# Graph attention layer followed by a relational graph convolution over edges

A Trainium2 kernel in raw Bass, and a series of changes to it. Each change is traced through the code, then its result is given.

The kernel runs as a series of blocks that hand tables to each other through DRAM: normalisation and projections, an attention pass over edges, a feed-forward stage with relation messages, a second edge pass, and a final normalisation. The attention pass walks windows `v` in two slots `u`, each window holding four pairs of edge tiles. The GpSimd engine gathers rows, the tensor engine forms per-edge keys in PSUM banks 0 to 3, turns indicators in banks 4 and 5 and sums in banks 6 and 7, while the vector engine forms scores and weighted values and the scalar engine takes exponentials. Hand-overs are counting semaphores, several with a head start, and `seen(v, j, ahead)` gives the count that stands for pair `j` of window `v`. `Steps` counts an engine's own steps where one of its instructions reads what an earlier one wrote.

## The inputs

The reference program's inputs, by name, type and shape:

~~~text
x: float32 [3125, 256]
src: int32 [50000]
dst: int32 [50000]
edge_type_8: int32 [50000]
L0_gnn_Wqkv: float32 [256, 768]
L0_gnn_bqkv: float32 [768]
L0_gnn_ln_attn_g: float32 [256]
L0_gnn_ln_attn_b: float32 [256]
L0_gnn_ln_res_g: float32 [256]
L0_gnn_ln_res_b: float32 [256]
L0_gnn_W_in: float32 [256, 1024]
L0_gnn_b_in: float32 [1024]
L0_gnn_W_out: float32 [1024, 256]
L0_gnn_b_out: float32 [256]
L1_gnn_basis: float32 [4, 256, 256]
L1_gnn_comp: float32 [8, 4]
L1_gnn_loop_w: float32 [256, 256]
L1_gnn_h_bias: float32 [256]
L1_gnn_ln_gamma: float32 [256]
L1_gnn_ln_beta: float32 [256]
~~~

## The kernel

This version passes the check below. Parts that the changes do not touch are left out, as marked.

~~~python
import concourse.bass as bass
from concourse import mybir
from contextlib import ExitStack
FP32 = mybir.dt.float32
BF16 = mybir.dt.bfloat16
I32 = mybir.dt.int32
I16 = mybir.dt.int16
ALU = mybir.AluOpType
ACT = mybir.ActivationFunctionType
AX = mybir.AxisListType
RMAX = bass.bass_isa.ReduceOp.max
N, D = 3125, 256
E = 50000
H = 8
DH = D // H
FF = 4 * D
R, NB = 8, 4
EPS = 1e-5
SCALE = float(D) ** -0.5
P = 125
NBLK = N // P
CH = 5
NCH = NBLK // CH
T = 8
PAIRS = T // 2
GE = P * T
G = E // GE
WIN = 128
NWIN = -(-N // WIN)
VMAX = G * NWIN
VTAB = G * (NWIN + 1)
AWORDS = 21380
KW = D + H
AW = D + H
NPAD = N + 3 * P
TINY = 1e-37
class Steps:
    def __init__(self, eng, sem):
        self.eng, self.sem, self.n, self.base = eng, sem, 0, 0
    def did(self, ins):
        self.n += 1
        return ins.then_inc(self.sem, 1)
    def loop(self, i, per):
        self.per, self.first, self.i = per, self.n, i
        self.base = i * per
    def end(self, trips):
        assert self.n - self.first == self.per, (self.n - self.first, self.per)
        self.base = 0
        self.n = self.first + self.per * trips
    def wait(self):
        self.eng.wait_ge(self.sem, self.base + self.n)
def program(nc, x, src, dst, edge_type, Wqkv, bqkv, ga, ba, gr, br, W_in, b_in, W_out, b_out,
            basis, comp, loop_w, h_bias, gamma, beta, out):
    qv_tab = nc.dram_tensor("qv_tab", (N, 2 * D), FP32).ap()
    k_tab = nc.dram_tensor("k_tab", (NPAD, 3 * KW), BF16).ap()
    dst16 = nc.dram_tensor("dst16", (G, GE), I16).ap()
    bounds = nc.dram_tensor("bounds", (G, 2), FP32).ap()
    att = nc.dram_tensor("att", (NPAD, AW), FP32).ap()
    rel = nc.dram_tensor("rel", (NPAD, D), FP32).ap()
    h_all = nc.dram_tensor("h_all", (N * R, D), FP32).ap()
# ... lines 61 to 63 left out
    with ctx:
        def sb(name, shape, dt=FP32):
            return ctx.enter_context(nc.sbuf_tensor(name, shape, dt))
        def sem(name):
            return ctx.enter_context(nc.semaphore(name))
        ps = ctx.enter_context(nc.psum_tensor("ps", [128, 8, 512], FP32))
# ... lines 70 to 108 left out
        A = sb("arena", [128, AWORDS])
        def carve():
            at = [0]
            def cut(shape, dt=FP32, parts=128):
                n = 1
                for s in shape:
                    n *= s
                words = n if dt in (FP32, I32) else (n + 1) // 2
                v = A[0:parts, at[0]:at[0] + words]
                at[0] += words
                assert at[0] <= AWORDS, at[0]
                if dt != FP32:
                    v = v.bitcast(dt)
                if len(shape) == 1:
                    return v
                names = "abcd"[:len(shape)]
                pat = "p (%s) -> p %s" % (" ".join(names), " ".join(names))
                return v.rearrange(pat, **{c: s for c, s in zip(names[1:], shape[1:])})
# ... lines 127 to 129 left out
        with nc.Block() as block:
# ... lines 131 to 207 left out
            def _(pool):
                own = Steps(pool, sem("pre_pool"))
                nc.gpsimd.iota(wof[:, 1:VTAB + 1].rearrange("p (w g) -> p w g", g=G), pattern=[[WIN, NWIN + 1], [0, G]],
                               base=0, channel_multiplier=0).then_inc(s_const, 1)
                nc.gpsimd.iota(gof[:, :].rearrange("p (w g) -> p w g", g=G), pattern=[[0, NWIN + 1], [1, G]],
                               base=0, channel_multiplier=0).then_inc(s_const, 1)
                nc.gpsimd.iota(iotai[:, :], pattern=[[1, 128]], base=0, channel_multiplier=0).then_inc(s_const, 1)
                nc.gpsimd.iota(trips[:, :], pattern=[[0, 1]], base=0, channel_multiplier=1).then_inc(s_const, 1)
                nc.gpsimd.memset(wof[:, 0:1], 0).then_inc(s_const, 1)
                nc.gpsimd.memset(nmx[:, :], 0.0).then_inc(s_const, 1)
                nc.gpsimd.memset(zero, 0.0).then_inc(zeroed, 1)
                nc.gpsimd.memset(kst[:, :, :, D:KW], 0.0).then_inc(zeroed, 1)
                pool.wait_ge(s_w2, 16 * 10)
                for r in range(R):
                    w = wrel[:, :, r * D:(r + 1) * D]
                    own.did(nc.gpsimd.tensor_scalar(w, base[:, 0, :, :], cmpb[:, r * NB:r * NB + 1], None, ALU.mult))
                for n in range(1, NB):
                    for half in range(2):
                        relations = range(half * R // 2, (half + 1) * R // 2)
                        for r in relations:
                            own.did(nc.gpsimd.tensor_scalar(wtmp[:, r % 4, :, :], base[:, n, :, :],
                                                            cmpb[:, r * NB + n:r * NB + n + 1], None, ALU.mult))
                        own.wait()
                        for r in relations:
                            w = wrel[:, :, r * D:(r + 1) * D]
                            own.did(nc.gpsimd.tensor_tensor(w, w, wtmp[:, r % 4, :, :], ALU.add))
                        own.wait()
                own.wait()
                pool.wait_ge(nmax_in, 1)
                nc.gpsimd.partition_all_reduce(nmr[:, :], nmx[:, :], 128, RMAX).then_inc(nmax_back, 1)
# ... lines 238 to 269 left out
            def _(pe):
                pe.wait_ge(s_w, 16 * 10)
                pe.wait_ge(ident_ready, 1)
                def turn(b, j):
                    pe.wait_ge(hn_ready, b + 1)
                    for k in range(2):
                        nc.tensor.transpose(ps[:, j % 2, k * P:k * P + P], hn[:, j, k * 128:k * 128 + 128],
                                            ident[0:P, 0:P]).then_inc(hT_in_psum, 1)
                def project(b, j):
                    pe.wait_ge(hT_ready, 2 * b + 2)
                    pe.wait_ge(qkv_taken, 2 * b + (10 if j == 0 else 6 if j == 1 else 8))
                    for c, bank, n in ((0, 2 + j % 2, 2 * D), (2 * D, 4 + j % 2, D)):
                        for k in range(2):
                            last = nc.tensor.matmul(ps[0:P, bank, 0:n], hT[:, j, k, :], wq[:, k, c:c + n],
                                                    start=(k == 0), stop=(k == 1))
                    last.then_inc(qkv_ready, 1)
                with pe.Fori(0, NCH) as i:
                    for j in range(CH + 1):
                        if j < CH:
                            turn(i * CH + j, j)
                        if j >= 1:
                            project(i * CH + j - 1, j - 1)
            @block.vector
            def _(dve):
# ... lines 294 to 311 left out
                with dve.Fori(0, NCH) as i:
                    own.loop(i, 4 * CH + 2)
                    def stats(tile, st, m, r, n, done):
# ... lines 315 to 322 left out
                        own.wait()
                        nc.vector.tensor_scalar(r[:, :], m[:, :, 1], EPS, None, ALU.add).then_inc(var_ready, 1)
                        dve.wait_ge(dev_ready, 2 * i + n + 1)
                        own.did(nc.vector.reciprocal(r[:, :], r[:, :]))
                        own.wait()
                    def x_(j):
                        return xs[:, bass.ds((i * CH + j) * D, D)]
                    def h_(j):
                        return hs[:, bass.ds((i * CH + j) * D, D)]
# ... lines 332 to 335 left out
                    for j in range(CH):
                        nc.vector.tensor_scalar(hn[:, j, :], h_(j), mvb[:, j, 0:1], rsb[:, j:j + 1],
                                                ALU.subtract, ALU.mult).then_inc(hn_ready, 1)
                    for j in range(CH + 3):
                        b = i * CH + j
# ... lines 341 to 347 left out
                        if 1 <= j <= CH:
                            dve.wait_ge(kh_ready, b)
                            nc.vector.tensor_tensor(r1[:, j - 1, :], kf[:, j - 1, :], kst[:, j - 1, 0, 0:D],
                                                    ALU.subtract).then_inc(r1_ready, 1)
                            dve.wait_ge(sq_ready, 2 * b)
                            nc.vector.tensor_reduce(nrm[:, bass.ds(b - 1, 1), :].rearrange("p o h -> p (o h)"),
                                                    sq[:, j - 1, :].rearrange("p (h d) -> p h d", d=DH),
                                                    AX.X, ALU.add).then_inc(sq_used, 1)
                        if 3 <= j:
                            dve.wait_ge(km_ready, b - 2)
                            nc.vector.tensor_tensor(kst[:, j - 3, 2, 0:D], r1[:, j - 3, :], kst[:, j - 3, 1, 0:D],
                                                    ALU.subtract).then_inc(kl_ready, 1)
                own.end(NCH)
                dve.wait_ge(s_e, 48)
# ... lines 362 to 396 left out
        with nc.Block() as block:
# ... lines 398 to 416 left out
            zeros = sem("zeros_ready")
            def seen(v, j, ahead):
                return PAIRS * v + j + 1 + ahead
            SCORES_AHEAD = 4
            EXP_AHEAD = 4
            WEIGHTED_AHEAD = 4
            SUMMED_AHEAD = 8
            KEYS_AHEAD = 8
            IND_AHEAD = 4
            def trip_count(eng):
                return eng.value_load(trips[0:1, 0:1], min_val=G // 2, max_val=VMAX // 2)
            @block.sync
            def _(sp):
# ... lines 430 to 432 left out
                def store(v, u):
# ... lines 434 to 438 left out
                    w = sp.value_load(wof[0:1, bass.ds(v + 1, 1)], min_val=0, max_val=NWIN * WIN)
                    sp.dma_start(att[bass.ds(w, WIN), :], osum[:, u, :]).then_inc(att_out, 16)
                sp.dma_start(att[0:WIN, :], osum[:, 0, :]).then_inc(att_out, 16)
                def load(v, u):
                        w = sp.value_load(wof[0:1, bass.ds(v + 1, 1)], min_val=0, max_val=NWIN * WIN)
                        g = sp.value_load(gof[0:1, bass.ds(v, 1)], min_val=0, max_val=G - 1)
                        sp.wait_ge(k_ready, seen(v - 2, 3, KEYS_AHEAD))
                        sp.nop(nofuse=True)
                        sp.dma_start(kwin[:, u, :], k_tab[bass.ds(w, WIN), :]).then_inc(kwin_in[u], 16)
                        sp.wait_ge(indT_ready, v + 1)
                        sp.nop(nofuse=True)
                        sp.dma_start(drow[:, u, :], dst16[bass.ds(g, 1), :].rearrange("o e -> (o e)").partition_broadcast(128)
                                     ).then_inc(drow_in[u], 16)
# ... lines 452 to 457 left out
                store(2 * nt - 1, 1)
                sp.wait_ge(drow_in[0], 16 * nt + 16)
                sp.nop(nofuse=True)
                sp.wait_ge(att_out, 32 * nt + 32)
                sp.nop(nofuse=True)
            @block.gpsimd
            def _(pool):
                nt = trip_count(pool)
                pool.wait_ge(zeros, 1)
                with pool.Fori(0, nt) as i:
                    for u in range(2):
                        v = 2 * i + u
                        g = pool.value_load(gof[0:1, bass.ds(v, 1)], min_val=0, max_val=G - 1)
                        pool.wait_ge(k_used, seen(v - 2, 3, SCORES_AHEAD))
                        nc.gpsimd.tensor_copy(idx[:, u, :], srcs[:, bass.ds(g * T, T)]).then_inc(idx_ready, 1)
                        pool.wait_ge(idx_ready, v + 1)
                        for t in range(T):
                            if t % 2 == 0:
                                pool.wait_ge(agg_done, seen(v - 2, t // 2, SUMMED_AHEAD))
                                pool.nop(nofuse=True)
                            pool.indirect_dma_start(
                                out=rowbuf[:, u * T + t, 0:2 * D], out_offset=None, in_=qv_tab,
                                in_offset=bass.IndirectOffsetOnAxis(ap=idx[:, u, t:t + 1], axis=0)).then_inc(row_in[u * T + t], 16)
            @block.scalar
            def _(act):
                nt = trip_count(act)
                act.sem_inc(exp_done, EXP_AHEAD)
                act.sem_inc(ind_ready, IND_AHEAD)
                act.sem_inc(osum_ready, 3)
                act.wait_ge(zeros, 1)
                def take(v, u):
                    act.wait_ge(win_done, v + 2)
                    act.wait_ge(att_stored, v + 2)
                    nc.scalar.activation(osum[:, u, :], ps[:, 6 + u, 0:AW], ACT.Copy).then_inc(osum_ready, 1)
                def indicators(v, u):
                    for half in range(2):
                        act.wait_ge(turn_ready, 2 * v + half + 1)
                        if half == 0:
                            act.wait_ge(agg_done, seen(v - 2, 3, SUMMED_AHEAD))
                        nc.scalar.activation(ind[:, u, 4 * half:4 * half + 4, :],
                                             ps[0:P, 4 + half, 0:4 * WIN // 2].bitcast(BF16).rearrange("p (t w) -> p t w", w=WIN),
                                             ACT.Copy).then_inc(ind_ready, 1)
                indicators(0, 0)
                with act.Fori(0, nt) as i:
                    for u in range(2):
                        v = 2 * i + u
                        def weights(j):
                            act.wait_ge(k_used, seen(v, j, SCORES_AHEAD))
                            nc.scalar.activation(rowbuf[:, u * T + 2 * j:u * T + 2 * j + 2, 2 * D:2 * D + H], sco[:, 2 * j:2 * j + 2, :], ACT.Exp,
                                                 bias=nbias[0:P, :], scale=SCALE).then_inc(exp_done, 1)
                        for j in range(PAIRS):
                            weights(j)
                            if j == 1:
                                take(v - 1, 1 - u)
                            if j == 2:
                                indicators(v + 1, 1 - u)
                take(2 * nt - 1, 1)
            @block.tensor
            def _(pe):
                nt = trip_count(pe)
                pe.sem_inc(k_ready, KEYS_AHEAD)
                pe.sem_inc(agg_done, SUMMED_AHEAD - PAIRS)
                pe.wait_ge(zeros, 1)
                def turn(v, u, half):
                    pe.wait_ge(ind_ready, 2 * v + half + 1 + IND_AHEAD - 2)
                    tiles = indT[:, u, :].rearrange("p (e t) -> p t e", t=T)
                    for t in range(4):
                        last = nc.tensor.transpose(ps[0:P, 4 + half, t * WIN // 2:(t + 1) * WIN // 2].bitcast(BF16),
                                                   tiles[:, 4 * half + t, :], identb[:, :])
                    last.then_inc(turn_ready, 1)
                def keys(n, v, u, j):
                    if j == 0:
                        pe.wait_ge(kwin_in[u], 16 * n + 16)
                    pe.wait_ge(k_used, seen(v, j - 2, SCORES_AHEAD))
                    tiles = indT[:, u, :].rearrange("p (e t) -> p t e", t=T)
                    for t in (2 * j, 2 * j + 1):
                        for c in range(3):
                            last = nc.tensor.matmul(ps[0:P, t % 4, 0:KW], tiles[:, t, :], kwin[:, u, c * KW:(c + 1) * KW],
                                                    start=(c == 0), stop=(c == 2))
                    last.then_inc(k_ready, 1)
                def add_up(v, u, j):
                    pe.wait_ge(w_ready, seen(v, j, WEIGHTED_AHEAD))
                    pe.wait_ge(ind_ready, 2 * v + j // 2 + 1 + IND_AHEAD)
                    if j == 0:
                        pe.wait_ge(osum_ready, v + 3)
                    for t in (2 * j, 2 * j + 1):
                        last = nc.tensor.matmul(ps[:, 6 + u, 0:AW], ind[:, u, t, :], rowbuf[:, u * T + t, D:2 * D + H],
                                                start=(t == 0), stop=False)
                    last.then_inc(agg_done, 1)
                def carry(v, u):
                    pe.wait_ge(osum_ready, v + 4)
                    pe.wait_ge(car_ready, v + 2)
                    nc.tensor.matmul(ps[:, 6 + u, 0:AW], car[:, u, :], osum[:, 1 - u, :], start=False, stop=True).then_inc(win_done, 1)
                def across(n, v, u):
                    pe.wait_ge(indT_ready, v + 3)
                    turn(v, u, 0)
                    turn(v, u, 1)
                    keys(n, v, u, 0)
                    add_up(v - 1, 1 - u, 2)
                    keys(n, v, u, 1)
                    add_up(v - 1, 1 - u, 3)
                    carry(v - 1, 1 - u)
                add_up(-1, 1, 0)
                add_up(-1, 1, 1)
                across(0, 0, 0)
                with pe.Fori(0, nt) as i:
                    for u in range(2):
                        v = 2 * i + u
                        keys(i, v, u, 2)
                        add_up(v, u, 0)
                        keys(i, v, u, 3)
                        add_up(v, u, 1)
                        across(i + u, v + 1, 1 - u)
            @block.vector
            def _(dve):
                nt = trip_count(dve)
                own = Steps(dve, sem("edge_dve"))
                dve.sem_inc(k_used, SCORES_AHEAD)
                dve.sem_inc(w_ready, WEIGHTED_AHEAD - 1)
                dve.sem_inc(indT_ready, 2)
                own.did(nc.vector.memset(rowbuf[:, T:2 * T, :], 0.0))
                own.did(nc.vector.memset(ind[:, 1, :, :], 0.0))
                own.did(nc.vector.memset(osum, 0.0))
                nc.vector.memset(car[:, 1, :], 0.0).then_inc(car_ready, 1)
                own.wait()
                dve.sem_inc(zeros, 1)
                def to_window(n, v, u):
                    dve.wait_ge(drow_in[u], 16 * n + 16)
                    dve.wait_ge(k_ready, seen(v - 2, 3, KEYS_AHEAD))
                    nc.vector.tensor_scalar(indT[:, u, :], drow[:, u, :], wnode[:, bass.ds(v, 1)], None,
                                            ALU.is_equal).then_inc(indT_ready, 1)
                to_window(0, 0, 0)
                with dve.Fori(0, nt) as i:
                    own.loop(i, 2 * 2 * PAIRS)
                    for u in range(2):
                        v = 2 * i + u
                        def weigh(v, u, j):
                            dve.wait_ge(exp_done, seen(v, j, EXP_AHEAD))
                            b = rowbuf[:, u * T + 2 * j:u * T + 2 * j + 2, :]
                            vals = b[:, :, D:2 * D].rearrange("p t (h d) -> p t h d", d=DH)
                            nc.vector.tensor_tensor(vals, vals, b[:, :, 2 * D:2 * D + H].unsqueeze(3).broadcast_to([P, 2, H, DH]),
                                                    ALU.mult).then_inc(w_ready, 1)
                        for j in range(PAIRS):
                            b = rowbuf[:, u * T + 2 * j:u * T + 2 * j + 2, :]
                            for t in (2 * j, 2 * j + 1):
                                dve.wait_ge(row_in[u * T + t], 16 * i + 16)
                            dve.wait_ge(k_ready, seen(v, j, KEYS_AHEAD))
                            bank = 2 * (j % 2)
                            own.did(nc.vector.tensor_tensor(b[:, :, 0:D], b[:, :, 0:D], ps[0:P, bank:bank + 2, 0:D], ALU.mult))
                            if j == 0:
                                nc.vector.tensor_scalar(car[:, u, :], iotaj[:, :], wcar[:, bass.ds(v, 1)], None,
                                                        ALU.is_equal).then_inc(car_ready, 1)
                            own.wait()
                            own.did(nc.vector.tensor_reduce(sco[:, 2 * j:2 * j + 2, :],
                                                            b[:, :, 0:D].rearrange("p t (h d) -> p t h d", d=DH), AX.X, ALU.add))
                            if j == 0:
                                weigh(v - 1, 1 - u, 3)
                            else:
                                weigh(v, u, j - 1)
                            own.wait()
                            nc.vector.tensor_tensor(sco[:, 2 * j:2 * j + 2, :], sco[:, 2 * j:2 * j + 2, :],
                                                    ps[0:P, bank:bank + 2, D:KW], ALU.subtract).then_inc(k_used, 1)
                            if j == 0:
                                to_window(i + u, v + 1, 1 - u)
                dve.wait_ge(exp_done, seen(2 * nt - 1, 3, EXP_AHEAD))
                b = rowbuf[:, 2 * T - 2:2 * T, :]
                vals = b[:, :, D:2 * D].rearrange("p t (h d) -> p t h d", d=DH)
                nc.vector.tensor_tensor(vals, vals, b[:, :, 2 * D:2 * D + H].unsqueeze(3).broadcast_to([P, 2, H, DH]),
                                        ALU.mult).then_inc(w_ready, 1)
        with nc.Block() as block:
            cut = carve()
            sums = cut([NBLK, AW], parts=P)
            yn = cut([CH, D], parts=P)
            yT = cut([2, CH * P])
            gT = cut([FF // 128, CH * P])
            h1T = cut([2, 2, P])
            h1s = cut([CH, D], parts=P)
# ... lines 635 to 647 left out
            PARTS = ((0, 3 * P), (3 * P, 2 * P))
            NPROD = FF // 128 * len(PARTS)
# ... lines 650 to 664 left out
            MID_STEPS = 2 + CH + 2 * CH + 1 + 14 + CH * (3 + 14)
            @block.sync
            def _(sp):
                for c in range(NCH):
                    sp.dma_start(sums[:, c * CH:(c + 1) * CH, :],
                                 att[c * CH * P:(c + 1) * CH * P, :].rearrange("(b p) d -> p b d", p=P)).then_inc(att_in, 16)
                    sp.wait_ge(att_in, 16 * c + 16)
                with sp.Fori(0, NCH) as i:
                    for j in range(CH):
                        b = i * CH + j
                        sp.wait_ge(msg_a, 2 * b + 4)
                        sp.nop(nofuse=True)
                        sp.wait_ge(msg_v, 2 * b + 4)
                        sp.nop(nofuse=True)
                        sp.dma_start(hall_v[bass.ds(b * P, P), :], msg[:, j % 2, :]).then_inc(msg_out, 16)
                        sp.wait_ge(msg_out, 16 * b + 16)
                        sp.nop(nofuse=True)
                        sp.sem_inc(msg_stored, 1)
            @block.gpsimd
            def _(pool):
                own = Steps(pool, sem("mid_pool"))
                with pool.Fori(0, NCH) as i:
                    own.loop(i, CH)
                    for j in range(CH):
                        x_b = xs[:, bass.ds((i * CH + j) * D, D)]
                        pool.wait_ge(x1_ready, i * CH + j + 1)
                        pool.nop(nofuse=True)
                        own.did(nc.gpsimd.tensor_tensor(x_b, x_b, hs[:, bass.ds((i * CH + j) * D, D)], ALU.add))
                        own.wait()
                        pool.nop(nofuse=True)
                        nc.gpsimd.tensor_tensor(x_b, x_b, rowb[:, 0, :], ALU.add).then_inc(x_ready, 1)
                    for j in range(CH):
                        h_b = hs[:, bass.ds((i * CH + j) * D, D)]
                        pool.wait_ge(loop_taken, i * CH + j + 3)
                        pool.nop(nofuse=True)
                        nc.gpsimd.tensor_tensor(h_b, h_b, rowb[:, 1, :], ALU.add)
            @block.scalar
            def _(act):
                act.sem_inc(hid_ready, 2)
                act.sem_inc(msg_a, 2)
                with act.Fori(0, NCH) as i:
                    for j in range(CH):
                        act.wait_ge(t_psum, 2 * (i * CH + j) + 2)
                        for k in range(2):
                            nc.scalar.activation(yT[:, k, j * P:(j + 1) * P], ps[:, j % 2, k * P:k * P + P], ACT.Identity,
                                                 bias=cols[:, 3, k:k + 1], scale=cols[:, 2, k:k + 1]).then_inc(yT_ready, 1)
                    for f in range(FF // 128):
                        for m, (c, n) in enumerate(PARTS):
                            act.wait_ge(hid_psum, i * NPROD + 2 * f + m + 1)
                            nc.scalar.activation(gT[:, f, c:c + n], ps[:, 2 + m, 0:n], ACT.Gelu,
                                                 bias=bin_[:, f:f + 1]).then_inc(hid_ready, 1)
                    for j in range(CH):
                        b = i * CH + j
                        o = b * D
                        act.wait_ge(st_ready, b + 1)
                        nc.scalar.activation(h1s[:, j, :], xs[:, bass.ds(o, D)], ACT.Relu,
                                             bias=nmb[:, j:j + 1], scale=rsb[:, j:j + 1]).then_inc(h1_ready, 1)
                        act.wait_ge(h1t_psum, 2 * b + 2)
                        nc.scalar.activation(h1T[:, j % 2, :, :], ps[:, j % 2, 0:2 * P].rearrange("p (k n) -> p k n", k=2),
                                             ACT.Copy).then_inc(h1T_ready, 1)
                        act.wait_ge(msg_stored, b + (2 if j == 0 else 1))
                        for c in range(2):
                            act.wait_ge(msg_psum, 4 * b + c + 1)
                            nc.scalar.activation(msg[:, j % 2, c * 512:(c + 1) * 512], ps[0:P, 2 + c, :],
                                                 ACT.Copy).then_inc(msg_a, 1)
            @block.tensor
            def _(pe):
                with pe.Fori(0, NCH) as i:
# ... lines 733 to 742 left out
                    for f in range(FF // 128):
                        for m, (c, n) in enumerate(PARTS):
                            pe.wait_ge(hid_ready, i * NPROD + 2 * f + m + 1)
                            for k in range(2):
                                last = nc.tensor.matmul(ps[:, 2 + m, 0:n], win[:, k, f * 128:(f + 1) * 128], yT[:, k, c:c + n],
                                                        start=(k == 0), stop=(k == 1))
                            last.then_inc(hid_psum, 1)
                    def feed(j):
                        b = i * CH + j
                        pe.wait_ge(hid_ready, i * NPROD + NPROD + 2)
                        pe.wait_ge(ff_taken, b + (2 if j == 0 else 1))
                        for f in range(FF // 128):
                            last = nc.tensor.matmul(ps[0:P, 4 + j % 2, 0:D], gT[:, f, j * P:(j + 1) * P], wout[:, f, :],
                                                    start=(f == 0), stop=(f == FF // 128 - 1))
                        last.then_inc(ff_psum, 1)
                    def messages(j):
                        b = i * CH + j
# ... lines 760 to 765 left out
                        for k in range(2):
                            last = nc.tensor.matmul(ps[0:P, j % 2, D:2 * D], h1T[:, j % 2, k, :], wloop[:, k, :],
                                                    start=(k == 0), stop=(k == 1))
                        last.then_inc(loop_psum, 1)
                        for c in range(4):
                            pe.wait_ge(msg_a if c < 2 else msg_v, 2 * b + c % 2 + 1)
                            for k in range(2):
                                last = nc.tensor.matmul(ps[0:P, (2, 3, 6, 7)[c], :], h1T[:, j % 2, k, :],
                                                        wrel[:, k, c * 512:(c + 1) * 512], start=(k == 0), stop=(k == 1))
                            last.then_inc(msg_psum, 1)
                    for j in range(CH + 1):
                        if j < CH:
# ... lines 778 to 781 left out
            def _(dve):
# ... lines 783 to 787 left out
                with dve.Fori(0, NCH) as i:
# ... lines 789 to 815 left out
                    for j in range(CH):
                        nc.vector.tensor_scalar(yn[:, j, :], hs[:, bass.ds((i * CH + j) * D, D)], mv[:, j, 0:1], rs[:, j:j + 1],
                                                ALU.subtract, ALU.mult).then_inc(yn_ready, 1)
                    for j in range(CH + 1):
                        b = i * CH + j
                        if j < CH:
                            x_b = xs[:, bass.ds(b * D, D)]
                            dve.wait_ge(ff_psum, b + 1)
                            dve.wait_ge(x_ready, b + 1)
                            nc.vector.tensor_tensor(x_b, x_b, ps[0:P, 4 + j % 2, 0:D], ALU.add).then_inc(ff_taken, 1)
                            dve.wait_ge(ff_taken, b + 3)
                            dve.nop(nofuse=True)
# ... lines 828 to 837 left out
                        if j >= 1:
                            h_b = hs[:, bass.ds((b - 1) * D, D)]
                            dve.wait_ge(loop_psum, b)
                            nc.vector.tensor_tensor(h_b, h1s[:, j - 1, :], ps[0:P, (j - 1) % 2, D:2 * D], ALU.add).then_inc(loop_taken, 1)
                            dve.wait_ge(msg_stored, b - 1 + (2 if j == 1 else 1))
                            for c in range(2, 4):
                                dve.wait_ge(msg_psum, 4 * (b - 1) + c + 1)
                                nc.vector.tensor_copy(msg[:, (j - 1) % 2, c * 512:(c + 1) * 512],
                                                      ps[0:P, 4 + c, :]).then_inc(msg_v, 1)
        with nc.Block() as block:
            cut = carve()
            rowbuf = cut([2 * T, D], parts=P)
            ind = cut([2, T, WIN], parts=P)
            dl = cut([2, T], parts=P)
            car = cut([2, WIN])
            osum = cut([2, D])
            idx = cut([2, T], I32, parts=P)
            row_in = [sem(f"message_in{t}") for t in range(2 * T)]
            dl_ready, ind_ready, car_ready, agg_done = sem("dl_ready"), sem("ind1_ready"), sem("car1_ready"), sem("summed1")
            win_done, osum_ready = sem("window1_done"), sem("osum1_ready")
            rel_out, rel_stored, idx_ready, zeros = sem("rel_out"), sem("rel_stored"), sem("idx1_ready"), sem("zeros1_ready")
            @block.sync
            def _(sp):
                nt = trip_count(sp)
                sp.sem_inc(rel_stored, 1)
                sp.wait_ge(zeros, 1)
                sp.dma_start(rel[0:WIN, :], osum[:, 1, :]).then_inc(rel_out, 16)
                with sp.Fori(0, nt) as i:
                    for u in range(2):
                        v = 2 * i + u
                        sp.wait_ge(osum_ready, v + 3)
                        sp.nop(nofuse=True)
                        sp.wait_ge(rel_out, 16 * (v + 1))
                        sp.nop(nofuse=True)
                        sp.sem_inc(rel_stored, 1)
                        w = sp.value_load(wof[0:1, bass.ds(v + 1, 1)], min_val=0, max_val=NWIN * WIN)
                        sp.dma_start(rel[bass.ds(w, WIN), :], osum[:, u, :]).then_inc(rel_out, 16)
                sp.wait_ge(rel_out, 32 * nt + 16)
                sp.nop(nofuse=True)
            @block.gpsimd
            def _(pool):
                nt = trip_count(pool)
                with pool.Fori(0, nt) as i:
                    for u in range(2):
                        v = 2 * i + u
                        g = pool.value_load(gof[0:1, bass.ds(v, 1)], min_val=0, max_val=G - 1)
                        pool.wait_ge(agg_done, 4 * v + 4)
                        nc.gpsimd.tensor_copy(idx[:, u, :], typs[:, bass.ds(g * T, T)]).then_inc(idx_ready, 1)
                        pool.wait_ge(idx_ready, v + 1)
                        for t in range(T):
                            if t % 2 == 0:
                                pool.wait_ge(agg_done, 4 * v + t // 2 + 1)
                                pool.nop(nofuse=True)
                            pool.indirect_dma_start(
                                out=rowbuf[:, u * T + t, :], out_offset=None, in_=h_all,
                                in_offset=bass.IndirectOffsetOnAxis(ap=idx[:, u, t:t + 1], axis=0)).then_inc(row_in[u * T + t], 16)
            @block.scalar
            def _(act):
                nt = trip_count(act)
                act.sem_inc(osum_ready, 2)
                with act.Fori(0, nt) as i:
                    for u in range(2):
                        v = 2 * i + u
                        act.wait_ge(win_done, v + 1)
                        act.wait_ge(rel_stored, v + 1)
                        nc.scalar.activation(osum[:, u, :], ps[:, 6 + u, 0:D], ACT.Copy).then_inc(osum_ready, 1)
            @block.tensor
            def _(pe):
                nt = trip_count(pe)
                pe.sem_inc(agg_done, 8)
                pe.wait_ge(zeros, 1)
                with pe.Fori(0, nt) as i:
                    for u in range(2):
                        v = 2 * i + u
                        pe.wait_ge(ind_ready, v + 1)
                        pe.wait_ge(osum_ready, v + 1)
                        for t in range(T):
                            pe.wait_ge(row_in[u * T + t], 16 * i + 16)
                            last = nc.tensor.matmul(ps[:, 6 + u, 0:D], ind[:, u, t, :], rowbuf[:, u * T + t, :],
                                                    start=(t == 0), stop=False)
                            if t % 2:
                                last.then_inc(agg_done, 1)
                        pe.wait_ge(osum_ready, v + 2)
                        pe.wait_ge(car_ready, v + 1)
                        nc.tensor.matmul(ps[:, 6 + u, 0:D], car[:, u, :], osum[:, 1 - u, :], start=False, stop=True).then_inc(win_done, 1)
            @block.vector
            def _(dve):
                nt = trip_count(dve)
                own = Steps(dve, sem("edge1_dve"))
                own.did(nc.vector.memset(osum, 0.0))
                own.wait()
                dve.sem_inc(zeros, 1)
                with dve.Fori(0, nt) as i:
                    for u in range(2):
                        v = 2 * i + u
                        g = dve.value_load(gof[0:1, bass.ds(v, 1)], min_val=0, max_val=G - 1)
                        dve.wait_ge(agg_done, 4 * v + 4)
                        dve.wait_ge(osum_ready, v + 1)
                        nc.vector.tensor_scalar(dl[:, u, :], dstf[:, bass.ds(g * T, T)], wst[0:P, bass.ds(v, 1)], None,
                                                ALU.subtract).then_inc(dl_ready, 1)
                        nc.vector.tensor_scalar(car[:, u, :], iotaj[:, :], wcar[:, bass.ds(v, 1)], None,
                                                ALU.is_equal).then_inc(car_ready, 1)
                        dve.wait_ge(dl_ready, v + 1)
                        for t in range(T):
                            last = nc.vector.tensor_scalar(ind[:, u, t, :], iotaj[0:P, :], dl[:, u, t:t + 1], None, ALU.is_equal)
                        last.then_inc(ind_ready, 1)
        with nc.Block() as block:
            cut = carve()
# ... lines 946 to 950 left out
            def _(sp):
                for c in range(NCH):
                    sp.dma_start(z[:, c * CH * D:(c + 1) * CH * D].rearrange("p (b d) -> p b d", d=D),
                                 rel[c * CH * P:(c + 1) * CH * P, :].rearrange("(b p) d -> p b d", p=P)).then_inc(rel_in, 16)
                    sp.wait_ge(rel_in, 16 * c + 16)
                with sp.Fori(0, NCH) as i:
                    for j in range(CH):
                        b = i * CH + j
                        sp.wait_ge(o_ready, b + 1)
                        sp.nop(nofuse=True)
                        sp.dma_start(out[bass.ds(b * P, P), :], z[:, bass.ds(b * D, D)]).then_inc(out_sem, 16)
                sp.wait_ge(out_sem, 16 * NBLK)
            @block.gpsimd
            def _(pool):
                own = Steps(pool, sem("last_pool"))
                with pool.Fori(0, NCH) as i:
                    own.loop(i, CH)
                    for j in range(CH):
                        b = i * CH + j
                        z_b = z[:, bass.ds(b * D, D)]
                        pool.wait_ge(n_ready, b + 1)
                        pool.nop(nofuse=True)
                        own.did(nc.gpsimd.tensor_tensor(z_b, z_b, rowb[:, 3, :], ALU.add))
                        own.wait()
                        pool.nop(nofuse=True)
                        nc.gpsimd.tensor_tensor(z_b, z_b, xs[:, bass.ds(b * D, D)], ALU.add).then_inc(o_ready, 1)
            @block.scalar
            def _(act):
                with act.Fori(0, NCH) as i:
                    for j in range(CH):
                        b = i * CH + j
                        z_b = z[:, bass.ds(b * D, D)]
                        act.wait_ge(z_ready, b + 1)
                        nc.scalar.activation(z_b, z_b, ACT.Gelu).then_inc(g_ready, 1)
            @block.vector
            def _(dve):
                own = Steps(dve, sem("last_dve"))
                with dve.Fori(0, NCH) as i:
                    dve.wait_ge(rel_in, 16 * i + 16)
                    for j in range(CH):
                        z_b = z[:, bass.ds((i * CH + j) * D, D)]
                        nc.vector.tensor_tensor(z_b, z_b, hs[:, bass.ds((i * CH + j) * D, D)], ALU.add).then_inc(z_ready, 1)
                with dve.Fori(0, NCH) as i:
                    own.loop(i, 2 * CH + 1 + 14 + CH)
                    for j in range(CH):
                        dve.wait_ge(g_ready, i * CH + j + 1)
                        dve.nop(nofuse=True)
                        own.did(nc.vector.bn_stats(st6[:, j, :], z[:, bass.ds((i * CH + j) * D, D)]))
                    own.wait()
                    dve.nop(nofuse=True)
                    for j in range(CH):
                        own.did(nc.vector.bn_aggr(mv[:, j, :], st6[:, j, :]))
                    own.wait()
                    own.did(nc.vector.tensor_scalar(vv[:, 0, :], mv[:, :, 1], EPS, None, ALU.add))
                    own.wait()
                    rsqrt(own, vv[:, 0, :], rs[:, :], vv[:, 1, :])
                    for j in range(CH):
                        z_b = z[:, bass.ds((i * CH + j) * D, D)]
                        own.did(nc.vector.tensor_scalar(z_b, z_b, mv[:, j, 0:1], rs[:, j:j + 1], ALU.subtract, ALU.mult))
                    own.wait()
                    for j in range(CH):
                        z_b = z[:, bass.ds((i * CH + j) * D, D)]
                        nc.vector.tensor_tensor(z_b, z_b, rowb[:, 2, :], ALU.mult).then_inc(n_ready, 1)
_INS = ['x', 'src', 'dst', 'edge_type_8', 'L0_gnn_Wqkv', 'L0_gnn_bqkv', 'L0_gnn_ln_attn_g', 'L0_gnn_ln_attn_b',
        'L0_gnn_ln_res_g', 'L0_gnn_ln_res_b', 'L0_gnn_W_in', 'L0_gnn_b_in', 'L0_gnn_W_out', 'L0_gnn_b_out',
        'L1_gnn_basis', 'L1_gnn_comp', 'L1_gnn_loop_w', 'L1_gnn_h_bias', 'L1_gnn_ln_gamma', 'L1_gnn_ln_beta']
def kernel(**inputs):
# ... lines 1018 to 1023 left out
    for name in _INS:
        a = _np.ascontiguousarray(inputs[name])
        arrays[f"in_{name}"] = a
        args.append(nc.dram_tensor(f"in_{name}", a.shape, _mybir.dt.from_np(a.dtype), kind="ExternalInput").ap())
    o = nc.dram_tensor("out", (N, D), _mybir.dt.float32, kind="ExternalOutput").ap()
# ... lines 1029 to 1032 left out
~~~

## The check

Each version is built for the chip and then run in the instruction-level simulator with its race detector on. The run must end, and the outputs must be finite and agree with the reference within bounds. A version can fail by a data race (a PSUM bank conflict among them), a semaphore race, a deadlock, NaN or inf, wrong values, a read of memory that it has not written, or a refusal by the build. The simulator fills memory that was never written with NaN and refuses most reads of bytes that still belong to an earlier tile.

## Change 1, to the kernel above

~~~diff
--- before.py
+++ after.py
@@ -563,11 +563,21 @@
                 with pe.Fori(0, nt) as i:
                     for u in range(2):
                         v = 2 * i + u
+                        pe.wait_ge(indT_ready, v + 3)
+                        turn(v, u, 0)
+                        turn(v, u, 1)
+                        keys(i, v, u, 0)
+                        add_up(v - 1, 1 - u, 2)
+                        keys(i, v, u, 1)
+                        add_up(v - 1, 1 - u, 3)
+                        carry(v - 1, 1 - u)
                         keys(i, v, u, 2)
                         add_up(v, u, 0)
                         keys(i, v, u, 3)
                         add_up(v, u, 1)
-                        across(i + u, v + 1, 1 - u)
+                add_up(2 * nt - 1, 1, 2)
+                add_up(2 * nt - 1, 1, 3)
+                carry(2 * nt - 1, 1)
             @block.vector
             def _(dve):
                 nt = trip_count(dve)
@@ -575,7 +585,7 @@
                 dve.sem_inc(k_used, SCORES_AHEAD)
                 dve.sem_inc(w_ready, WEIGHTED_AHEAD - 1)
                 dve.sem_inc(indT_ready, 2)
-                own.did(nc.vector.memset(rowbuf[:, T:2 * T, :], 0.0))
+                own.did(nc.vector.memset(rowbuf, 0.0))
                 own.did(nc.vector.memset(ind[:, 1, :, :], 0.0))
                 own.did(nc.vector.memset(osum, 0.0))
                 nc.vector.memset(car[:, 1, :], 0.0).then_inc(car_ready, 1)
~~~

The tensor engine's loop body now spells out the steps of `across` for the current window, a tail follows the loop, and the vector engine zeroes all of `rowbuf`. Two things are to be checked: whether each window's steps are issued exactly once over prologue, loop and tail, so that `k_ready`, `turn_ready`, `agg_done` and `win_done` match their waiters, and whether the `rowbuf` memset precedes every gather into it.

`across(0, 0, 0)` still stands ahead of the loop, and the body now starts with the same steps for its own `v`. At `i = 0`, `u = 0` the tensor engine therefore issues `turn(0, 0, 0)` a second time. That call waits for `ind_ready` at 0 + 0 + 1 + 4 - 2 = 3, and the head start alone is 4. `indicators(0, 0)` reads bank 4 after the first `turn`, and its increment makes 5. Between the two turns, both `add_up` calls ask for `ind_ready` 4 and `carry(-1, 1)` for `osum_ready` 3, all head starts. The second transpose thus writes bank 4, partitions 0 to 124, unordered against the scalar engine's read, which the Trainium skill's PSUM page calls a collision.

The repeated `carry(-1, 1)` is a second fault: it lifts `win_done` to 2, which releases `take(0, 0)` early. It follows the repeated turns in program order, so bank 4 is met first.

The `rowbuf` memset is counted by `own.did`; `own.wait()` precedes `zeros`, and the gathers wait for `zeros`. That place holds.

Verdict: it fails with a data race.

Result: the version failed with a data race.

~~~text
PsumBankConflict: PSUM bank conflict (core 0): PE WRITE(ps) and the earlier Activation READ(ps) both use PSUM bank 4, partitions 0-31, and nothing orders them: the earlier instruction is Activation instruction #187 and engine PE is only synchronized with Activation instructions through #186. Two engines may not access one 2048-byte PSUM bank within the same 32-partition quadrant at the same time, reads included and whether or not their bytes overlap (here partitions 0-124 on Activation and 0-124 on PE): the bank is one single-ported RAM per partition and the hardware does not arbitrate. On trn2 the NEFF runs to completion and NRT reports TRAINIUM_NC_ERROR_TYPE_PSUM_COLLISION (NRT_EXEC_COMPLETED_WITH_ERR, code 1004), a colliding read can return corrupted data and a colliding Activation or DVE write is mostly dropped; measured for every pairing of a PE write, an Activation read or write and a DVE read or write in one block, clean across quadrants and across banks. Order the two with a semaphore wait, or put them on different banks. (neuron-cc's scheduler fences such pairs, in a pass concourse does not run; Tile serializes the accesses to each PSUM bank.)
[cut]
~~~

## Change 2, to the kernel above

~~~diff
--- before.py
+++ after.py
@@ -515,7 +515,7 @@
             @block.tensor
             def _(pe):
                 nt = trip_count(pe)
-                pe.sem_inc(k_ready, KEYS_AHEAD)
+                pe.sem_inc(k_ready, KEYS_AHEAD - 1)
                 pe.sem_inc(agg_done, SUMMED_AHEAD - PAIRS)
                 pe.wait_ge(zeros, 1)
                 def turn(v, u, half):
@@ -525,6 +525,9 @@
                         last = nc.tensor.transpose(ps[0:P, 4 + half, t * WIN // 2:(t + 1) * WIN // 2].bitcast(BF16),
                                                    tiles[:, 4 * half + t, :], identb[:, :])
                     last.then_inc(turn_ready, 1)
+                for t in (2, 3):
+                    last = nc.tensor.matmul(ps[0:P, t, 0:KW], indT[:, 1, 0:P], kwin[:, 1, 0:KW], start=True, stop=True)
+                last.then_inc(k_ready, 1)
                 def keys(n, v, u, j):
                     if j == 0:
                         pe.wait_ge(kwin_in[u], 16 * n + 16)
@@ -572,12 +575,15 @@
             def _(dve):
                 nt = trip_count(dve)
                 own = Steps(dve, sem("edge_dve"))
-                dve.sem_inc(k_used, SCORES_AHEAD)
+                dve.sem_inc(k_used, SCORES_AHEAD - 1)
                 dve.sem_inc(w_ready, WEIGHTED_AHEAD - 1)
                 dve.sem_inc(indT_ready, 2)
                 own.did(nc.vector.memset(rowbuf[:, T:2 * T, :], 0.0))
                 own.did(nc.vector.memset(ind[:, 1, :, :], 0.0))
                 own.did(nc.vector.memset(osum, 0.0))
+                own.did(nc.vector.memset(sco, 0.0))
+                own.did(nc.vector.memset(indT[:, 1, :], 0.0))
+                own.did(nc.vector.memset(kwin[:, 1, :], 0.0))
                 nc.vector.memset(car[:, 1, :], 0.0).then_inc(car_ready, 1)
                 own.wait()
                 dve.sem_inc(zeros, 1)
@@ -586,6 +592,12 @@
                     dve.wait_ge(k_ready, seen(v - 2, 3, KEYS_AHEAD))
                     nc.vector.tensor_scalar(indT[:, u, :], drow[:, u, :], wnode[:, bass.ds(v, 1)], None,
                                             ALU.is_equal).then_inc(indT_ready, 1)
+                def shift(j, reduced):
+                    bank = 2 * (j % 2)
+                    dve.wait_ge(own.sem, reduced)
+                    nc.vector.tensor_tensor(sco[:, 2 * j:2 * j + 2, :], sco[:, 2 * j:2 * j + 2, :],
+                                            ps[0:P, bank:bank + 2, D:KW], ALU.subtract).then_inc(k_used, 1)
+                dve.wait_ge(k_ready, seen(-1, 3, KEYS_AHEAD))
                 to_window(0, 0, 0)
                 with dve.Fori(0, nt) as i:
                     own.loop(i, 2 * 2 * PAIRS)
@@ -603,7 +615,9 @@
                                 dve.wait_ge(row_in[u * T + t], 16 * i + 16)
                             dve.wait_ge(k_ready, seen(v, j, KEYS_AHEAD))
                             bank = 2 * (j % 2)
+                            reduced = own.base + own.n
                             own.did(nc.vector.tensor_tensor(b[:, :, 0:D], b[:, :, 0:D], ps[0:P, bank:bank + 2, 0:D], ALU.mult))
+                            shift((j - 1) % PAIRS, reduced)
                             if j == 0:
                                 nc.vector.tensor_scalar(car[:, u, :], iotaj[:, :], wcar[:, bass.ds(v, 1)], None,
                                                         ALU.is_equal).then_inc(car_ready, 1)
~~~

The change adds a `shift` function called after the next pair's product, primes it with two matmuls and three memsets, and lowers the head starts of `k_ready` and `k_used` by one. Two things are to be checked: whether the first `shift` reads only written `sco` and `ps`, and whether each pair of `sco` is subtracted once, with one `k_used` increment per pair.

Six memsets are counted by `own` before `zeros`, including `sco` and slot 1 of `indT` and `kwin`. The tensor engine waits for `zeros`, fills banks 2 and 3 and lifts `k_ready` from 7 to 8, and the vector engine waits for `seen(-1, 3, KEYS_AHEAD)` = 8. The first `shift` takes pair 3 with `reduced` = 6, so it reads only written data.

The subtraction after the pair's second `own.wait()` is still in the loop. For pair 0 of window 0 it writes `sco[:, 0:2, :]` and increments only `k_used`. At `j = 1`, `shift(0, 8)` reads the same `sco`. Its wait counts six memsets, one product and one reduction, so nothing orders it behind that first subtraction. The Trainium skill's VectorE page says the drain does not make a same-engine read-after-write safe. It also measures that an intervening operation removes the stale read, and two stand here, so this breaks the simulator's rule.

The second fault harms any machine: each pair but pair 3 of the last window is subtracted twice, and `k_used` reaches 6 and frees `weights(1)` early. That follows the same instruction.

Verdict: it fails with a data race.

Result: the version failed with a data race.

~~~text
RaceCondition: Single-core race (core 0)
READ(arena) without proper synchronization with prior op WRITE(arena) which is DVE instruction #315, but this READ is only synchronized with DVE instructions through #313.
Prior Instruction I-1732 : DVE TensorTensor wait:S[edge_dve]>=R[DVE_tmp_1729] out=[dt.float32@arena_set+13944:[[21380, 125], [1, 16]]] in=[dt.float32@arena_set+13944:[[21380, 125], [1, 16]], dt.float32@ps_set+256:[[4096, 125], [512, 2], [1, 8]]] op=AluOpType.subtract  update:S[scores_ready]++1
Current Instruction I-1751 : DVE TensorTensor wait:S[edge_dve]>=R[DVE_tmp_1729] out=[dt.float32@arena_set+13944:[[21380, 125], [1, 16]]] in=[dt.float32@arena_set+13944:[[21380, 125], [1, 16]], dt.float32@ps_set+256:[[4096, 125], [512, 2], [1, 8]]] op=AluOpType.subtract  update:S[scores_ready]++1
~~~

## Change 3, to the kernel above

~~~diff
--- before.py
+++ after.py
@@ -515,7 +515,7 @@
             @block.tensor
             def _(pe):
                 nt = trip_count(pe)
-                pe.sem_inc(k_ready, KEYS_AHEAD)
+                pe.sem_inc(k_ready, KEYS_AHEAD - 1)
                 pe.sem_inc(agg_done, SUMMED_AHEAD - PAIRS)
                 pe.wait_ge(zeros, 1)
                 def turn(v, u, half):
@@ -525,6 +525,9 @@
                         last = nc.tensor.transpose(ps[0:P, 4 + half, t * WIN // 2:(t + 1) * WIN // 2].bitcast(BF16),
                                                    tiles[:, 4 * half + t, :], identb[:, :])
                     last.then_inc(turn_ready, 1)
+                for t in (2, 3):
+                    last = nc.tensor.matmul(ps[0:P, t, 0:KW], indT[:, 1, 0:P], kwin[:, 1, 0:KW], start=True, stop=True)
+                last.then_inc(k_ready, 1)
                 def keys(n, v, u, j):
                     if j == 0:
                         pe.wait_ge(kwin_in[u], 16 * n + 16)
@@ -572,12 +575,15 @@
             def _(dve):
                 nt = trip_count(dve)
                 own = Steps(dve, sem("edge_dve"))
-                dve.sem_inc(k_used, SCORES_AHEAD)
+                dve.sem_inc(k_used, SCORES_AHEAD - 1)
                 dve.sem_inc(w_ready, WEIGHTED_AHEAD - 1)
                 dve.sem_inc(indT_ready, 2)
                 own.did(nc.vector.memset(rowbuf[:, T:2 * T, :], 0.0))
                 own.did(nc.vector.memset(ind[:, 1, :, :], 0.0))
                 own.did(nc.vector.memset(osum, 0.0))
+                own.did(nc.vector.memset(sco, 0.0))
+                own.did(nc.vector.memset(indT[:, 1, :], 0.0))
+                own.did(nc.vector.memset(kwin[:, 1, :], 0.0))
                 nc.vector.memset(car[:, 1, :], 0.0).then_inc(car_ready, 1)
                 own.wait()
                 dve.sem_inc(zeros, 1)
@@ -586,6 +592,12 @@
                     dve.wait_ge(k_ready, seen(v - 2, 3, KEYS_AHEAD))
                     nc.vector.tensor_scalar(indT[:, u, :], drow[:, u, :], wnode[:, bass.ds(v, 1)], None,
                                             ALU.is_equal).then_inc(indT_ready, 1)
+                def shift(j, reduced):
+                    bank = 2 * (j % 2)
+                    dve.wait_ge(own.sem, reduced)
+                    nc.vector.tensor_tensor(sco[:, 2 * j:2 * j + 2, :], sco[:, 2 * j:2 * j + 2, :],
+                                            ps[0:P, bank:bank + 2, D:KW], ALU.subtract).then_inc(k_used, 1)
+                dve.wait_ge(k_ready, seen(-1, 3, KEYS_AHEAD))
                 to_window(0, 0, 0)
                 with dve.Fori(0, nt) as i:
                     own.loop(i, 2 * 2 * PAIRS)
@@ -603,7 +615,9 @@
                                 dve.wait_ge(row_in[u * T + t], 16 * i + 16)
                             dve.wait_ge(k_ready, seen(v, j, KEYS_AHEAD))
                             bank = 2 * (j % 2)
+                            reduced = own.base + own.n
                             own.did(nc.vector.tensor_tensor(b[:, :, 0:D], b[:, :, 0:D], ps[0:P, bank:bank + 2, 0:D], ALU.mult))
+                            shift((j - 1) % PAIRS, reduced)
                             if j == 0:
                                 nc.vector.tensor_scalar(car[:, u, :], iotaj[:, :], wcar[:, bass.ds(v, 1)], None,
                                                         ALU.is_equal).then_inc(car_ready, 1)
@@ -614,11 +628,10 @@
                                 weigh(v - 1, 1 - u, 3)
                             else:
                                 weigh(v, u, j - 1)
-                            own.wait()
-                            nc.vector.tensor_tensor(sco[:, 2 * j:2 * j + 2, :], sco[:, 2 * j:2 * j + 2, :],
-                                                    ps[0:P, bank:bank + 2, D:KW], ALU.subtract).then_inc(k_used, 1)
                             if j == 0:
                                 to_window(i + u, v + 1, 1 - u)
+                own.end(nt)
+                shift(PAIRS - 1, own.n)
                 dve.wait_ge(exp_done, seen(2 * nt - 1, 3, EXP_AHEAD))
                 b = rowbuf[:, 2 * T - 2:2 * T, :]
                 vals = b[:, :, D:2 * D].rearrange("p t (h d) -> p t h d", d=DH)
~~~

The change moves each pair's subtraction from `sco` into `shift`, run after the next pair's product, with a primed first call, a call after the loop and lower head starts. Two things are to be checked: whether `keys`, `weights` and `shift` can always proceed under the `k_used` counts without overwriting an unread bank, and whether the first `shift` reads only written `sco` and `ps`.

`k_used` starts at 3 and every `shift` adds 1, so the primed call makes 4 and pair `j` of window `v` makes `4 * v + j + 5`, the value `weights(j)` waits for. `keys` of pair `j` waits for `4 * v + j + 3`, the subtraction of pair `j - 2`, which used the same banks. That `shift` waits for `reduced`, which counts its pair's product and reduction, so both reads of the bank are over. The vector engine's step `j` needs `keys` of pair `j`, and the `shift` of `j - 2` was issued one step earlier. The `add_up` ahead of those `keys` takes the pair three back, weighed two steps earlier. `weigh` follows its pair's `shift`. The call after the loop brings `k_used` to `8 * nt + 4`, which the last `weights(3)` needs.

The first `shift` waits for `own` at 6, all six memsets, so pair 3 of `sco` is written. Banks 2 and 3 come from matmuls on zeroed operands behind `zeros`; these lift `k_ready` from 7 to 8, and the vector engine waits for `seen(-1, 3, KEYS_AHEAD)` = 8.

Verdict: it passes the check.

Result: the version passed the check.

## Change 4, to the kernel above

This one passes the check and is taken as given; later changes start from it.

~~~diff
--- before.py
+++ after.py
@@ -852,7 +852,7 @@
             car = cut([2, WIN])
             osum = cut([2, D])
             idx = cut([2, T], I32, parts=P)
-            row_in = [sem(f"message_in{t}") for t in range(2 * T)]
+            row_in = [sem(f"message_in{t}") for t in range(T)]
             dl_ready, ind_ready, car_ready, agg_done = sem("dl_ready"), sem("ind1_ready"), sem("car1_ready"), sem("summed1")
             win_done, osum_ready = sem("window1_done"), sem("osum1_ready")
             rel_out, rel_stored, idx_ready, zeros = sem("rel_out"), sem("rel_stored"), sem("idx1_ready"), sem("zeros1_ready")
@@ -870,7 +870,7 @@
                         sp.wait_ge(rel_out, 16 * (v + 1))
                         sp.nop(nofuse=True)
                         sp.sem_inc(rel_stored, 1)
-                        w = sp.value_load(wof[0:1, bass.ds(v + 1, 1)], min_val=0, max_val=NWIN * WIN)
+                        w = sp.value_load(wof[0:1, bass.ds(v + 1, 1)], min_val=0, max_val=N - 1)
                         sp.dma_start(rel[bass.ds(w, WIN), :], osum[:, u, :]).then_inc(rel_out, 16)
                 sp.wait_ge(rel_out, 32 * nt + 16)
                 sp.nop(nofuse=True)
@@ -886,11 +886,11 @@
                         pool.wait_ge(idx_ready, v + 1)
                         for t in range(T):
                             if t % 2 == 0:
-                                pool.wait_ge(agg_done, 4 * v + t // 2 + 1)
+                                pool.wait_ge(agg_done, 4 * v + 4 + t // 2 + 1)
                                 pool.nop(nofuse=True)
                             pool.indirect_dma_start(
-                                out=rowbuf[:, u * T + t, :], out_offset=None, in_=h_all,
-                                in_offset=bass.IndirectOffsetOnAxis(ap=idx[:, u, t:t + 1], axis=0)).then_inc(row_in[u * T + t], 16)
+                                out=rowbuf[:, t, :], out_offset=None, in_=h_all,
+                                in_offset=bass.IndirectOffsetOnAxis(ap=idx[:, u, t:t + 1], axis=0)).then_inc(row_in[t], 16)
             @block.scalar
             def _(act):
                 nt = trip_count(act)
@@ -912,8 +912,8 @@
                         pe.wait_ge(ind_ready, v + 1)
                         pe.wait_ge(osum_ready, v + 1)
                         for t in range(T):
-                            pe.wait_ge(row_in[u * T + t], 16 * i + 16)
-                            last = nc.tensor.matmul(ps[:, 6 + u, 0:D], ind[:, u, t, :], rowbuf[:, u * T + t, :],
+                            pe.wait_ge(row_in[t], 16 * v + 16)
+                            last = nc.tensor.matmul(ps[:, 6 + u, 0:D], ind[:, u, t, :], rowbuf[:, t, :],
                                                     start=(t == 0), stop=False)
                             if t % 2:
                                 last.then_inc(agg_done, 1)
~~~

## Change 5, on top of change 4

~~~diff
--- before.py
+++ after.py
@@ -852,7 +852,7 @@
             car = cut([2, WIN])
             osum = cut([2, D])
             idx = cut([2, T], I32, parts=P)
-            row_in = [sem(f"message_in{t}") for t in range(T)]
+            row_in = [sem(f"message_in{t}") for t in range(2 * T)]
             dl_ready, ind_ready, car_ready, agg_done = sem("dl_ready"), sem("ind1_ready"), sem("car1_ready"), sem("summed1")
             win_done, osum_ready = sem("window1_done"), sem("osum1_ready")
             rel_out, rel_stored, idx_ready, zeros = sem("rel_out"), sem("rel_stored"), sem("idx1_ready"), sem("zeros1_ready")
@@ -969,10 +969,8 @@
                         b = i * CH + j
                         z_b = z[:, bass.ds(b * D, D)]
                         pool.wait_ge(n_ready, b + 1)
-                        pool.nop(nofuse=True)
                         own.did(nc.gpsimd.tensor_tensor(z_b, z_b, rowb[:, 3, :], ALU.add))
                         own.wait()
-                        pool.nop(nofuse=True)
                         nc.gpsimd.tensor_tensor(z_b, z_b, xs[:, bass.ds(b * D, D)], ALU.add).then_inc(o_ready, 1)
             @block.scalar
             def _(act):
@@ -994,7 +992,6 @@
                     own.loop(i, 2 * CH + 1 + 14 + CH)
                     for j in range(CH):
                         dve.wait_ge(g_ready, i * CH + j + 1)
-                        dve.nop(nofuse=True)
                         own.did(nc.vector.bn_stats(st6[:, j, :], z[:, bass.ds((i * CH + j) * D, D)]))
                     own.wait()
                     dve.nop(nofuse=True)
~~~

The change creates `2 * T` `row_in` semaphores again, and removes two `pool.nop` calls and one `dve.nop` call between waits and instructions in the last block. Two things are to be checked: whether the waits on `n_ready`, `own` and `g_ready` still order the following accesses to `z` without those nops, and whether the longer `row_in` list fits and leaves the used semaphores' counts consistent.

`pool.wait_ge(n_ready, b + 1)` still directly precedes the first add on `z_b`, and the vector engine's multiply for block `b` carries increment `b + 1` of `n_ready`. `own.wait()` still stands between the two GpSimd adds and counts `5 * i + j + 1` of the first one. `dve.wait_ge(g_ready, i * CH + j + 1)` still precedes `bn_stats`, and the Gelu that writes that block carries the matching increment. The nops hold no count and raise no semaphore. The Trainium skill's page on advanced engine details states that an engine instruction itself waits for semaphore readiness, and `nc.scalar.activation(z_b, z_b, ACT.Gelu)` already follows its wait with no nop. Each access to `z` stays ordered.

`row_in` now has 16 entries, the same number that the printed kernel creates at this line, so the list fits. In the version it starts from, the gathers increment `row_in[t]` and the tensor engine waits for `row_in[t]` at `16 * v + 16`, with `t` from 0 to 7. Entries 8 to 15 are neither raised nor awaited, so the eight used counts are unchanged.

Verdict: it passes the check.

Result: the version passed the check.
